# A change to a kernel

A Trainium2 kernel in Tile. Each change is traced through the code before it is run; then its result is given, and at the end why.

## The inputs

From the reference program:

~~~python
kernel_name = 'mk_perceiver_d1_seqx_r2_31ae89'
~~~

The reference program's inputs, by name, type and shape:

~~~text
x: float32 [16, 128, 512]
ctx_1024: float32 [16, 2048, 512]
L0_attn_Wq_down: float32 [512, 1024]
L0_attn_Wk_down: float32 [512, 1024]
L0_attn_Wv_down: float32 [512, 1024]
L0_attn_Wq_up_c: float32 [64, 16]
L0_attn_Wq_up_e: float32 [64, 16]
L0_attn_Wk_up_c: float32 [64, 16]
L0_attn_Wk_up_e: float32 [64, 16]
L0_attn_Wv_up: float32 [64, 32]
L0_attn_Wc: float32 [512, 512]
L0_ffn_Wr: float32 [8, 512]
L0_ffn_A: float32 [8, 64, 512]
L0_ffn_Bw: float32 [8, 512, 64]
~~~

## The kernel

This version passes the check below.

~~~python
import math
from contextlib import ExitStack
import numpy as np
import concourse.bass as bass
import concourse.tile as tile
from concourse import bacc, mybir
from concourse._compat import with_exitstack
from concourse.bass_utils import run_bass_kernel_spmd
F32 = mybir.dt.float32
I32 = mybir.dt.int32
U32 = mybir.dt.uint32
AF = mybir.ActivationFunctionType
ALU = mybir.AluOpType
AX = mybir.AxisListType
PSUM = bass.MemoryType.PSUM
P = 128
B, S, V, D = 16, 128, 2048, 512
H, L, DH = 16, 64, 32
DE = DH // 2
E, R = 8, 64
KC = D // P
VC = V // 512
HC = H // 4
TOP = 2
EPS = 1e-5
SCALE = 1.0 / math.sqrt(DH)
NEG = -1e30
C_ID, C_MASK, C_COS, C_SIN, C_BLK = 0, 128, 256, 384, 512
C_ONE, C_TWO, C_ONER, C_TWOR, C_RANK, C_P = 514, 515, 516, 517, 518, 519
C_N = 520
PARTNERS = [i ^ 1 for i in range(DH)]
def constants():
    c = np.zeros((P, C_N), np.float32)
    c[:, C_ID : C_ID + P] = np.eye(P)
    c[:, C_MASK : C_MASK + P] = np.where(np.tril(np.ones((S, S), bool)), 0.0, NEG)
    inv = (1.0 / np.float32(10000.0) ** (np.arange(0, DE, 2, dtype=np.float32) / DE)).astype(np.float32)
    freqs = np.arange(S, dtype=np.float32)[:, None] * inv[None, :]
    emb = np.concatenate((freqs, freqs), axis=-1)
    cos, sin = np.ones((DH, S), np.float32), np.zeros((DH, S), np.float32)
    cos[DE:] = np.cos(emb).T
    sin[DE:] = np.sin(emb).T * np.tile(np.array([-1.0, 1.0], np.float32), DE // 2)[:, None]
    c[:, C_COS : C_COS + S] = np.tile(cos, (4, 1))
    c[:, C_SIN : C_SIN + S] = np.tile(sin, (4, 1))
    c[:, C_BLK : C_BLK + 2] = np.arange(P)[:, None] // 32 % 2 == np.arange(2)[None, :]
    at = np.arange(P)
    c[:, C_ONE], c[:, C_TWO] = at < R, at >= R
    c[:, C_ONER], c[:, C_TWOR] = R * (at < R), R * (at >= R)
    c[:, C_RANK], c[:, C_P] = at % R, at
    return c
@with_exitstack
def perceiver_block(ctx: ExitStack, tc: tile.TileContext, io: dict, out: bass.AP):
    nc = tc.nc
    const = ctx.enter_context(tc.tile_pool(name="const", bufs=1))
    p1 = ctx.enter_context(tc.tile_pool(name="p1", bufs=1))
    p2 = ctx.enter_context(tc.tile_pool(name="p2", bufs=2))
    p3 = ctx.enter_context(tc.tile_pool(name="p3", bufs=3))
    p4 = ctx.enter_context(tc.tile_pool(name="p4", bufs=4))
    p5 = ctx.enter_context(tc.tile_pool(name="p5", bufs=5))
    ps_tr = ctx.enter_context(tc.tile_pool(name="ps_tr", bufs=3, space=PSUM))
    ps_sc = ctx.enter_context(tc.tile_pool(name="ps_sc", bufs=2, space=PSUM))
    ps_acc = ctx.enter_context(tc.tile_pool(name="ps_acc", bufs=3, space=PSUM))
    cst = const.tile([P, C_N], F32, name="cst")
    nc.gpsimd.dma_start(cst, io["consts"])
    ident = cst[:, C_ID : C_ID + P]
    ones = const.tile([P, P], F32, name="ones")
    nc.gpsimd.memset(ones, 1.0)
    mhalf = const.tile([P, 1], F32, name="mhalf")
    nc.gpsimd.memset(mhalf, -0.5)
    def matmul(*args, **kwargs):
        tc.keep_in_program_order(nc.tensor.matmul(*args, **kwargs))
    def transpose(*args):
        tc.keep_in_program_order(nc.tensor.transpose(*args))
    written = True
    def load(*args):
        dma = nc.sync.dma_start(*args)
        if written:
            tc.keep_in_program_order(dma)
    def bank(pool, tag, name):
        return pool.tile([P, 512], F32, tag=tag, name=name)
    def column(at):
        return cst[:, at : at + 1]
    def layernorm(src, name, n=P, tag="h"):
        stats = p2.tile([P, 6], F32, tag="stats", name=f"st_{name}")[:n]
        nc.vector.bn_stats(stats, src)
        mv = p2.tile([P, 2], F32, tag="mv", name=f"mv_{name}")[:n]
        nc.vector.bn_aggr(mv, stats)
        rstd = p2.tile([P, 1], F32, tag="rstd", name=f"rs_{name}")[:n]
        nc.gpsimd.tensor_scalar_add(rstd, mv[:, 1:2], EPS)
        nc.gpsimd.tensor_tensor(rstd, rstd, mhalf[:n], ALU.pow)
        h = (p2 if tag == "h" else p1).tile([P, D], F32, tag=tag, name=f"{tag}_{name}")[:n]
        nc.vector.tensor_scalar(h, src, mv[:, 0:1], rstd, ALU.subtract, ALU.mult)
        return h
    def transposed(src, dst, name, at=(0, 1, 2, 3)):
        tr = bank(ps_tr, "tr", f"tr_{name}")
        for c, i in enumerate(at):
            transpose(tr[:, c * P : (c + 1) * P], src[:, i * P : (i + 1) * P], ident)
        nc.scalar.copy(dst, tr.rearrange("p (c t) -> p c t", c=4))
    def turn(src, at, name):
        t = p5.tile([P, 4, P], F32, tag="pT", name=f"pT_{name}")
        transposed(src, t, f"p_{name}", at)
        return t
    w = {}
    def load_weight(n, tag="ctxT"):
        down[n] = []
        for g in range(2):
            t = p4.tile([P, 4, D], F32, tag=tag, name=f"down_{n}_{g}")
            load(
                t, io[f"W{n}_downT"][g * 512 : (g + 1) * 512].rearrange("(a p) c -> p a c", p=P)
            )
            down[n].append(t)
    up = const.tile([P, 3, DH], F32, name="up")
    down = {}
    def fold_products(i, n, g):
        banks = [bank(ps_acc, "acc", f"fold_{n}_{g}_{j}") for j in range(2)]
        for a in range(4):
            for j, ps in enumerate(banks):
                rows = slice(j * L, (j + 1) * L)
                matmul(
                    ps[a * DH : (a + 1) * DH, :], up[rows, i, :], down[n][g][rows, a, :],
                    start=True, stop=True,
                )
        folded = []
        for j, ps in enumerate(banks):
            t = p5.tile([P, D], F32, tag="pT", name=f"folded_{n}_{g}_{j}")
            (nc.vector.tensor_copy if j else nc.scalar.copy)(t, ps)
            folded.append(t)
        return folded
    def fold_turned(n, g, folded):
        if n not in w:
            w[n] = const.tile([P, KC, D], F32, name=f"w_{n}")
        by_head = w[n].rearrange("p c (g a j e) -> p c g a j e", g=2, a=4, j=2)
        for j, t in enumerate(folded):
            tr = bank(ps_tr, "tr", f"tr_fold_{n}_{g}_{j}")
            for c in range(KC):
                transpose(tr[:, c * P : (c + 1) * P], t[:, c * P : (c + 1) * P], ident)
            (nc.vector.tensor_copy if j else nc.scalar.copy)(
                by_head[:, :, g, :, j, :], tr.rearrange("p (c a e) -> p c a e", c=KC, a=4)
            )
    xs, turned_cts, cts = {}, {}, {}
    scores, firsts, values, lasts, routes = {}, {}, {}, {}, {}
    def load_x(b):
        xs[b] = p3.tile([P, D], F32, tag="x", name=f"x_{b}")
        load(xs[b], io["x"][b])
    def load_turned(b, vs=range(VC)):
        for v in vs:
            t = p4.tile([P, KC, 512], F32, tag="ctxT", name=f"ctxT_{b}_{v}")
            load(t, io["ctxT"][b, v])
            turned_cts.setdefault(b, []).append(t)
    def load_ctx(b, vs=range(VC)):
        for v in vs:
            t = p4.tile([P, 4, D], F32, tag="ctx", name=f"ctx_{b}_{v}")
            load(
                t, io["ctx"][b, v * 512 : (v + 1) * 512].rearrange("(p j) d -> p j d", j=4)
            )
            cts.setdefault(b, []).append(t)
    def score(b):
        h = layernorm(xs[b], f"1_{b}")
        yield
        hT = p2.tile([P, KC, S], F32, tag="hT1", name=f"hT1_{b}")
        transposed(h, hT, f"1_{b}")
        yield
        sc = p2.tile([P, V], F32, tag="sc", name=f"sc_{b}")
        mx = p2.tile([P, VC], F32, tag="mx", name=f"mx_{b}")
        for v, ct in enumerate(turned_cts.pop(b)):
            ps = bank(ps_sc, "sc", f"psc_{b}_{v}")
            for c in range(KC):
                matmul(ps, hT[:, c, :], ct[:, c, :], start=(c == 0), stop=(c == KC - 1))
            nc.vector.tensor_scalar(
                sc[:, v * 512 : (v + 1) * 512], ps, 1.0, None, ALU.mult, ALU.max,
                accum_out=mx[:, v : v + 1],
            )
            if v < VC - 1:
                yield
        nm = p2.tile([P, 1], F32, tag="nm", name=f"nm_{b}")
        nc.vector.tensor_reduce(nm, mx, AX.X, ALU.max, negate=True)
        den = p2.tile([P, 1], F32, tag="den", name=f"den_{b}")
        nc.scalar.activation(sc, sc, AF.Exp, bias=nm, accum_out=den)
        rden = p2.tile([P, 1], F32, tag="rden", name=f"rden_{b}")
        nc.vector.reciprocal(rden, den)
        scores[b] = (sc, rden)
        yield
    def attend(b):
        sc, rden = scores.pop(b)
        acc = bank(ps_acc, "acc", f"av_{b}")
        turned = [turn(sc, range(4 * i, 4 * i + 4), f"{b}_{i}") for i in range(2)]
        yield
        for v, ct in enumerate(cts.pop(b)):
            now = turned.pop(0)
            for j in range(4):
                matmul(
                    acc, now[:, j, :], ct[:, j, :],
                    start=(v == 0 and j == 0), stop=(v == VC - 1 and j == 3),
                )
            if v + 2 < VC:
                turned.append(turn(sc, range(4 * (v + 2), 4 * (v + 2) + 4), f"{b}_{v + 2}"))
            if v < VC - 1:
                yield
        x1 = p2.tile([P, D], F32, tag="x1", name=f"x1_{b}")
        nc.vector.scalar_tensor_tensor(x1, acc, rden, xs.pop(b), ALU.mult, ALU.add)
        firsts[b] = (x1, layernorm(x1, f"2_{b}"))
        yield
    def inner(b):
        x1, h = firsts.pop(b)
        hT = p1.tile([P, KC, S], F32, tag="hT2", name=f"hT2_{b}")
        transposed(h, hT, f"2_{b}")
        yield
        heads_first = {}
        for n in ("q", "k"):
            ps = bank(ps_acc, "acc", f"{n}_{b}")
            for m in range(HC):
                for c in range(KC):
                    matmul(
                        ps[:, m * P : (m + 1) * P], w[n][:, c, m * P : (m + 1) * P], hT[:, c, :],
                        start=(c == 0), stop=(c == KC - 1),
                    )
            partner = p1.tile([P, HC, S], F32, tag=f"{n}P", name=f"{n}P_{b}")
            nc.vector.stream_shuffle(partner.rearrange("p c t -> p (c t)"), ps, PARTNERS)
            t = p1.tile([P, HC, S], F32, tag=f"{n}T", name=f"{n}T_{b}")
            nc.vector.tensor_tensor(
                t, ps.rearrange("p (c t) -> p c t", c=HC),
                cst[:, None, C_COS : C_COS + S].to_broadcast([P, HC, S]), ALU.mult,
            )
            nc.gpsimd.tensor_tensor(
                partner, partner, cst[:, None, C_SIN : C_SIN + S].to_broadcast([P, HC, S]), ALU.mult
            )
            nc.vector.tensor_tensor(t, t, partner, ALU.add)
            heads_first[n] = t
            yield
        qT, kT = heads_first["q"], heads_first["k"]
        vv = p2.tile([P, D], F32, tag="vv", name=f"vv_{b}")
        ps = bank(ps_acc, "acc", f"v_{b}")
        for c in range(KC):
            matmul(ps, hT[:, c, :], w["v"][:, c, :], start=(c == 0), stop=(c == KC - 1))
        nc.scalar.copy(vv, ps)
        values[b] = (x1, vv)
        yield
        att = p1.tile([P, H, S], F32, tag="att", name=f"att_{b}")
        nmx = p2.tile([P, H], F32, tag="nmx", name=f"nmx_{b}")
        sm = p2.tile([P, H], F32, tag="sm", name=f"sm_{b}")
        rsm = p2.tile([P, H], F32, tag="rsm", name=f"rsm_{b}")
        kbs = []
        for c in range(HC):
            kb = p4.tile([P, 2, S], F32, tag="kb", name=f"kb_{b}_{c}")
            nc.vector.tensor_tensor(
                kb,
                kT[:, c : c + 1, :].to_broadcast([P, 2, S]),
                cst[:, C_BLK : C_BLK + 2, None].to_broadcast([P, 2, S]),
                ALU.mult,
            )
            kbs.append(kb)
        pss = [
            bank(pool, tag, f"pss_{b}_{tag}_{half}")
            for pool, tag in ((ps_sc, "sc"), (ps_acc, "acc")) for half in range(2)
        ]
        for c, kb in enumerate(kbs):
            for half in range(2):
                of = slice(half * 2 * DH, (half + 1) * 2 * DH)
                matmul(
                    pss[c // 2 * 2 + half][:, c % 2 * 2 * S : (c % 2 + 1) * 2 * S],
                    qT[of, c, :], kb[of].rearrange("p h t -> p (h t)"),
                    start=True, stop=True,
                )
        for group, ps in enumerate(pss):
            hs = slice(4 * group, 4 * group + 4)
            nc.vector.tensor_tensor(
                att[:, hs, :],
                ps.rearrange("p (h t) -> p h t", h=4),
                cst[:, None, C_MASK : C_MASK + S].to_broadcast([P, 4, S]),
                ALU.add,
            )
            nc.vector.tensor_reduce(nmx[:, hs], att[:, hs, :], AX.X, ALU.max)
            nc.vector.tensor_scalar_mul(nmx[:, hs], nmx[:, hs], -SCALE)
            for i in range(hs.start, hs.stop):
                nc.scalar.activation(
                    att[:, i, :], att[:, i, :], AF.Exp,
                    bias=nmx[:, i : i + 1], scale=SCALE, accum_out=sm[:, i : i + 1],
                )
            nc.vector.reciprocal(rsm[:, hs], sm[:, hs])
            nc.vector.tensor_tensor(
                att[:, hs, :], att[:, hs, :], rsm[:, hs, None].to_broadcast([P, 4, S]), ALU.mult
            )
        yield
        flat = att.rearrange("p h t -> p (h t)")
        def heads(c):
            first = c // 2 * 8 + c % 2 * 2
            return first, first + 1, first + 4, first + 5
        now = [turn(flat, heads(c), f"a_{b}_{c}") for c in range(HC)]
        yield
        acc = bank(ps_acc, "acc", f"y_{b}")
        for c in range(HC):
            for j in range(4):
                at = c * P + j * DH
                matmul(
                    acc[j * DH : (j + 1) * DH, c * P : (c + 1) * P],
                    vv[:, at : at + DH], now[c][:, j, :], start=True, stop=True,
                )
        yT = p1.tile([P, HC, S], F32, tag="yT", name=f"yT_{b}")
        nc.scalar.copy(yT, acc.rearrange("p (c t) -> p c t", c=HC))
        yield
        acc = bank(ps_acc, "acc", f"o_{b}")
        for c in range(HC):
            matmul(acc, yT[:, c, :], w["c"][:, c, :], start=(c == 0), stop=(c == HC - 1))
        x2 = p2.tile([P, D], F32, tag="x2", name=f"x2_{b}")
        nc.vector.tensor_tensor(x2, acc, x1, ALU.add)
        lasts[b] = (x2, layernorm(x2, f"3_{b}"))
        yield
    def small(b, n, tag, dtype=F32):
        return p2.tile([P, n], dtype, tag=f"g_{tag}", name=f"g_{tag}_{b}")
    def shares(b, first):
        share, part = small(b, E * KC, "share"), small(b, E, "part")
        share = share.rearrange("p (e c) -> p e c", e=E)
        nc.vector.tensor_tensor(
            share,
            w["r"].rearrange("p c e -> p e c"),
            first[:, None, :].to_broadcast([P, E, KC]),
            ALU.mult,
        )
        nc.vector.tensor_reduce(part, share, AX.X, ALU.add)
        return part
    def route(b, part):
        lg = bank(ps_tr, "tr", f"lg_{b}")
        matmul(lg[:, :E], ones, part, start=True, stop=True)
        z, top, best = small(b, E, "z"), small(b, 8, "top"), small(b, 8, "best", U32)
        nc.vector.tensor_copy(z, lg[:, :E])
        nc.vector.max(top, z)
        nc.vector.max_index(best, top, z)
        at, row, rows = small(b, TOP, "at"), small(b, 1, "row"), small(b, 1, "rows", I32)
        blocks = small(b, TOP, "blocks", I32)
        nc.vector.tensor_copy(at, best[:, :TOP])
        nc.vector.tensor_scalar(blocks, at, float(P), column(C_P), ALU.mult, ALU.add)
        nc.vector.tensor_scalar(row, at[:, 1:2], column(C_TWOR), column(C_RANK), ALU.mult, ALU.add)
        nc.vector.scalar_tensor_tensor(rows, at[:, 0:1], column(C_ONER), row, ALU.mult, ALU.add)
        each = p1.tile([P, TOP, KC * R], F32, tag="each", name=f"each_{b}")
        for i in range(TOP):
            nc.gpsimd.indirect_dma_start(
                each[:, i, :], None, io["A"],
                bass.IndirectOffsetOnAxis(ap=blocks[:, i : i + 1], axis=0),
            )
        wb = p2.tile([P, D], F32, tag="wb", name=f"wb_{b}")
        nc.gpsimd.indirect_dma_start(
            wb, None, io["BT"], bass.IndirectOffsetOnAxis(ap=rows, axis=0)
        )
        wa = p2.tile([P, KC, TOP, R], F32, tag="wa", name=f"wa_{b}")
        nc.gpsimd.tensor_copy(
            wa.rearrange("p c i r -> p i c r"), each.rearrange("p i (c r) -> p i c r", c=KC)
        )
        wa = wa.rearrange("p c i r -> p c (i r)")
        nm, ex, dn, gate = small(b, 1, "nm"), small(b, 1, "ex"), small(b, 1, "dn"), small(b, 1, "gate")
        nc.vector.tensor_scalar_mul(nm, top[:, 0:1], -1.0)
        nc.scalar.activation(ex, top[:, 1:2], AF.Exp, bias=nm)
        nc.vector.tensor_scalar_add(dn, ex, 1.0)
        nc.vector.reciprocal(dn, dn)
        nc.vector.tensor_scalar(gate, ex, column(C_TWO), column(C_ONE), ALU.mult, ALU.add)
        nc.vector.tensor_scalar(gate, gate, dn, None, ALU.mult)
        routes[b] = (wa, wb, gate)
    def early(b):
        x1, vv = values[b]
        def column_of(row, name):
            tr = bank(ps_tr, "tr", f"tr_{name}")
            for c in range(KC):
                matmul(tr[:, c : c + 1], row[:, c * P : (c + 1) * P], ones[:1, :1], start=True, stop=True)
            return tr[:, :KC]
        column = column_of(vv[:1, :], f"v0_{b}")
        v0 = small(b, KC, "v0")
        nc.vector.tensor_copy(v0, column)
        yield
        acc = bank(ps_acc, "acc", f"o0_{b}")
        for c in range(KC):
            matmul(acc[:1, :], v0[:, c : c + 1], w["c"][:, c, :], start=(c == 0), stop=(c == KC - 1))
        row = p1.tile([1, D], F32, tag="row", name=f"row_{b}")
        nc.vector.tensor_tensor(row, acc[:1, :], x1[:1, :], ALU.add)
        h = layernorm(row, f"row_{b}", 1, "hrow")
        yield
        part = shares(b, column_of(h, f"row_{b}"))
        yield
        route(b, part)
        yield
    def experts(b):
        x2, h = lasts.pop(b)
        res = p2.tile([P, D], F32, tag="res", name=f"res_{b}")
        nc.gpsimd.tensor_tensor(res, x2, h, ALU.add)
        hT = p2.tile([P, KC, S], F32, tag="hT3", name=f"hT3_{b}")
        transposed(h, hT, f"3_{b}")
        yield
        if b not in routes:
            route(b, shares(b, hT[:, :, 0]))
            yield
        wa, wb, gate = routes.pop(b)
        ps = bank(ps_acc, "acc", f"mid_{b}")
        for c in range(KC):
            matmul(ps[:, :S], wa[:, c, :], hT[:, c, :], start=(c == 0), stop=(c == KC - 1))
        mid = p2.tile([P, S], F32, tag="mid", name=f"mid_{b}")
        nc.scalar.activation(mid, ps[:, :S], AF.Copy, scale=gate)
        yield
        o = p2.tile([P, D], F32, tag="o", name=f"out_{b}")
        n = D // 2 if b == B - 1 else D
        for at in range(0, D, n):
            cols = slice(at, at + n)
            ps = bank(ps_acc, "acc", f"ffn_{b}_{at}")
            matmul(ps[:, cols], mid, wb[:, cols], start=True, stop=True)
            nc.vector.tensor_tensor(o[:, cols], ps[:, cols], res[:, cols], ALU.add)
            (nc.sync if b == B - 1 else nc.gpsimd).dma_start(out[b][:, cols], o[:, cols])
        yield
    gens = {}
    def step(kind, b, n=1):
        if not 0 <= b < B:
            return
        if (kind, b) not in gens:
            gens[kind, b] = kind(b)
        for _ in range(n):
            next(gens[kind, b])
    load_x(0)
    load_turned(0, [0])
    load_x(1)
    load_turned(0, [1, 2, 3])
    for v in range(VC):
        load_turned(1, [v])
        load_ctx(0, [v])
    load(up, io["up"])
    step(score, 0, 5)
    step(score, 1, 2)
    step(score, 0)
    step(score, 1, 3)
    load_weight("q")
    load_weight("k")
    step(attend, 0, 2)
    step(score, 1)
    load_weight("v", "ctx")
    step(attend, 0, 3)
    load_x(2)
    step(score, 2)
    load_ctx(1, [0, 1])
    load_turned(2)
    load_ctx(1, [2, 3])
    w["c"] = const.tile([P, KC, D], F32, name="w_c")
    load(w["c"], io["Wc"].rearrange("(c p) n -> p c n", p=P))
    w["r"] = const.tile([P, KC, E], F32, name="w_r")
    load(w["r"], io["WrT"].rearrange("(c p) n -> p c n", p=P))
    halves = [(i, n, g) for i, n in enumerate(("q", "k", "v")) for g in range(2)]
    ready = None
    for i, n, g in halves:
        folded = fold_products(i, n, g)
        if ready:
            fold_turned(*ready)
        ready = (n, g, folded)
    step(inner, 0)
    fold_turned(*ready)
    written = False
    for b in range(B - 2):
        if 2 < b + 2 < B:
            load_turned(b + 2)
        step(inner, b, 2)
        step(experts, b - 1)
        step(score, b + 2)
        step(inner, b)
        step(experts, b - 1)
        step(score, b + 2, 3)
        step(attend, b + 1)
        step(inner, b)
        step(attend, b + 1, 2)
        step(score, b + 2)
        step(attend, b + 1)
        step(inner, b)
        step(attend, b + 1)
        if b + 2 < B:
            load_ctx(b + 2)
        if b + 3 < B:
            load_x(b + 3)
        step(inner, b)
        step(experts, b - 1)
        step(inner, b)
        step(inner, b + 1)
        step(experts, b - 1)
        step(score, b + 3)
    y, z = B - 2, B - 1
    step(inner, y, 2)
    step(experts, y - 1)
    step(inner, y)
    step(experts, y - 1)
    step(attend, z, 5)
    step(inner, y)
    step(experts, y - 1)
    step(inner, z)
    step(experts, y - 1)
    step(inner, z, 3)
    step(inner, y)
    step(early, z)
    step(inner, y)
    step(inner, z)
    step(inner, y)
    step(early, z)
    step(experts, y)
    step(inner, z)
    step(early, z)
    step(experts, y)
    step(inner, z)
    step(early, z)
    step(inner, z)
    step(experts, y, 2)
    step(experts, z, 3)
def up_weights(p):
    up = [np.concatenate((p[f"W{n}_up_c"], p[f"W{n}_up_e"]), axis=1) for n in ("q", "k")]
    up = np.stack(up + [p["Wv_up"]], axis=1)
    return np.concatenate((up, up))
def kernel(**inputs):
    def laid(a):
        return np.ascontiguousarray(a)
    p = {k.removeprefix("L0_attn_").removeprefix("L0_ffn_"): np.asarray(v) for k, v in inputs.items()}
    arrays = {
        "x": laid(p["x"]),
        "ctx": laid(p["ctx_1024"]),
        "ctxT": laid(
            p["ctx_1024"].reshape(B, VC, P, 4, KC, P).transpose(0, 1, 5, 4, 3, 2)
        ).reshape(B, VC, P, KC, 512),
        "Wq_downT": laid(p["Wq_down"].T),
        "Wk_downT": laid(p["Wk_down"].T),
        "Wv_downT": laid(p["Wv_down"].T),
        "up": laid(up_weights(p)),
        "Wc": laid(p["Wc"]),
        "WrT": laid(p["Wr"].T),
        "A": laid(p["A"].reshape(E, R, KC, P).transpose(0, 3, 2, 1)).reshape(E * P, KC * R),
        "BT": laid(p["Bw"].transpose(0, 2, 1).reshape(E * R, D)),
        "consts": constants(),
    }
    nc = bacc.Bacc("TRN2", target_bir_lowering=False, num_devices=1)
    io = {
        n: nc.dram_tensor(f"in_{n}_dram", a.shape, F32, kind="ExternalInput").ap()
        for n, a in arrays.items()
    }
    out = nc.dram_tensor("out_0_dram", (B, S, D), F32, kind="ExternalOutput").ap()
    with tile.TileContext(nc) as tc:
        perceiver_block(tc, io, out)
    r = run_bass_kernel_spmd(nc, [{f"in_{n}_dram": a for n, a in arrays.items()}], core_ids=[0])
    return r.results[0]["out_0_dram"]
~~~

## The check

Each version is built for the chip and then run in the instruction-level simulator with its race detector on. The run must end, and the outputs must be finite and agree with the reference within bounds. A version can fail by a data race, a semaphore race, a deadlock, NaN or inf, wrong values, a read of memory that it has not written, or a refusal by the build. The simulator fills memory that was never written with NaN and refuses most reads of bytes that still belong to an earlier tile. Tile gives a tile its slot at its first write; tiles of one tag take their slots in the order in which the code first writes them, while other ready work may be reordered; a deadlock over slots is found when the kernel is built.

## Change 1, to the kernel above

~~~diff
--- before.py
+++ after.py
@@ -159,40 +159,63 @@
         hT = p2.tile([P, KC, S], F32, tag="hT1", name=f"hT1_{b}")
         transposed(h, hT, f"1_{b}")
         yield
-        sc = p2.tile([P, V], F32, tag="sc", name=f"sc_{b}")
-        mx = p2.tile([P, VC], F32, tag="mx", name=f"mx_{b}")
+        sc = p2.tile([P, VC, 4, S], F32, tag="sc", name=f"sc_{b}")
+        mx = p1.tile([P, 4, S], F32, tag="mx", name=f"mx_{b}")
         for v, ct in enumerate(turned_cts.pop(b)):
-            ps = bank(ps_sc, "sc", f"psc_{b}_{v}")
-            for c in range(KC):
-                matmul(ps, hT[:, c, :], ct[:, c, :], start=(c == 0), stop=(c == KC - 1))
-            nc.vector.tensor_scalar(
-                sc[:, v * 512 : (v + 1) * 512], ps, 1.0, None, ALU.mult, ALU.max,
-                accum_out=mx[:, v : v + 1],
-            )
+            ps = bank(ps_sc, "sc", f"psc_{b}_{v}").rearrange("p (j t) -> p j t", j=4)
+            for j in range(4):
+                for c in range(KC):
+                    matmul(
+                        ps[:, j, :], ct[:, c, j * P : (j + 1) * P], hT[:, c, :],
+                        start=(c == 0), stop=(c == KC - 1),
+                    )
+            nc.scalar.copy(sc[:, v], ps)
+            if v:
+                nc.vector.tensor_tensor(mx, ps, mx if v > 1 else sc[:, 0], ALU.max)
             if v < VC - 1:
                 yield
+        def halved(t, op):
+            nc.vector.tensor_tensor(t[:, :2], t[:, :2], t[:, 2:], op)
+            nc.vector.tensor_tensor(t[:, 0], t[:, 0], t[:, 1], op)
+            return t[:, 0]
+        most = halved(mx, ALU.max)
+        yield
+        tr = bank(ps_tr, "tr", f"tr_m_{b}")
+        transpose(tr[:, :S], most, ident)
         nm = p2.tile([P, 1], F32, tag="nm", name=f"nm_{b}")
-        nc.vector.tensor_reduce(nm, mx, AX.X, ALU.max, negate=True)
-        den = p2.tile([P, 1], F32, tag="den", name=f"den_{b}")
-        nc.scalar.activation(sc, sc, AF.Exp, bias=nm, accum_out=den)
-        rden = p2.tile([P, 1], F32, tag="rden", name=f"rden_{b}")
-        nc.vector.reciprocal(rden, den)
-        scores[b] = (sc, rden)
+        nc.vector.tensor_reduce(nm, tr[:, :S], AX.X, ALU.max, negate=True)
+        diag = p1.tile([P, S], F32, tag="diag", name=f"diag_{b}")
+        nc.vector.tensor_scalar(diag, ident, nm, None, ALU.mult)
+        yield
+        spread = bank(ps_tr, "tr", f"spread_{b}")
+        matmul(spread[:, :S], ones, diag, start=True, stop=True)
+        for v in range(VC):
+            nc.vector.tensor_tensor(
+                sc[:, v], sc[:, v], spread[:, None, :S].to_broadcast([P, 4, S]), ALU.add
+            )
+            nc.scalar.activation(sc[:, v], sc[:, v], AF.Exp)
+        sums = p1.tile([P, 4, S], F32, tag="mx", name=f"sums_{b}")
+        for v in range(1, VC):
+            nc.vector.tensor_tensor(sums, sc[:, v], sums if v > 1 else sc[:, 0], ALU.add)
+        part = p2.tile([P, S], F32, tag="part", name=f"part_{b}")
+        nc.vector.tensor_tensor(sums[:, :2], sums[:, :2], sums[:, 2:], ALU.add)
+        nc.vector.tensor_tensor(part, sums[:, 0], sums[:, 1], ALU.add)
+        scores[b] = (sc, part)
         yield
     def attend(b):
-        sc, rden = scores.pop(b)
+        sc, part = scores.pop(b)
         acc = bank(ps_acc, "acc", f"av_{b}")
-        turned = [turn(sc, range(4 * i, 4 * i + 4), f"{b}_{i}") for i in range(2)]
-        yield
         for v, ct in enumerate(cts.pop(b)):
-            now = turned.pop(0)
             for j in range(4):
                 matmul(
-                    acc, now[:, j, :], ct[:, j, :],
+                    acc, sc[:, v, j, :], ct[:, j, :],
                     start=(v == 0 and j == 0), stop=(v == VC - 1 and j == 3),
                 )
-            if v + 2 < VC:
-                turned.append(turn(sc, range(4 * (v + 2), 4 * (v + 2) + 4), f"{b}_{v + 2}"))
+            if v == 0:
+                den = bank(ps_tr, "tr", f"den_{b}")
+                matmul(den[:, :1], part, ones[:, :1], start=True, stop=True)
+                rden = p2.tile([P, 1], F32, tag="rden", name=f"rden_{b}")
+                nc.vector.reciprocal(rden, den[:, :1])
             if v < VC - 1:
                 yield
         x1 = p2.tile([P, D], F32, tag="x1", name=f"x1_{b}")
@@ -420,13 +443,21 @@
     step(score, 0, 5)
     step(score, 1, 2)
     step(score, 0)
-    step(score, 1, 3)
+    step(score, 1)
+    step(score, 0)
+    step(score, 1)
+    step(score, 0)
+    step(score, 1)
     load_weight("q")
     load_weight("k")
-    step(attend, 0, 2)
+    step(attend, 0)
+    step(score, 1)
+    step(attend, 0)
     step(score, 1)
     load_weight("v", "ctx")
-    step(attend, 0, 3)
+    step(attend, 0)
+    step(score, 1)
+    step(attend, 0)
     load_x(2)
     step(score, 2)
     load_ctx(1, [0, 1])
@@ -455,12 +486,12 @@
         step(inner, b)
         step(experts, b - 1)
         step(score, b + 2, 3)
-        step(attend, b + 1)
         step(inner, b)
         step(attend, b + 1, 2)
         step(score, b + 2)
         step(attend, b + 1)
         step(inner, b)
+        step(score, b + 2)
         step(attend, b + 1)
         if b + 2 < B:
             load_ctx(b + 2)
@@ -469,6 +500,7 @@
         step(inner, b)
         step(experts, b - 1)
         step(inner, b)
+        step(score, b + 2)
         step(inner, b + 1)
         step(experts, b - 1)
         step(score, b + 3)
@@ -477,8 +509,9 @@
     step(experts, y - 1)
     step(inner, y)
     step(experts, y - 1)
-    step(attend, z, 5)
+    step(attend, z, 2)
     step(inner, y)
+    step(attend, z, 2)
     step(experts, y - 1)
     step(inner, z)
     step(experts, y - 1)
~~~

### Trace

1. Hunks in order.
 - `score`: `sc` becomes `[P, VC, 4, S]` (p2, tag `sc`). `mx` becomes `[P, 4, S]` in p1, one buffer. Score matmuls swap operands. `halved`, a transpose into ps_tr, `diag` (p1), a `spread` bank, an exp per chunk, `sums` (p1, tag `mx` again) and `part` (p2) are new.
 - `attend`: turns are removed, `sc[:, v, j, :]` becomes the stationary operand, and a `den` bank (ps_tr) and `rden` are added.
 - Prologue: the steps of `score` 0 and 1 and `attend` 0 are interleaved anew.
 - Loop: one `attend` step is removed and two `score(b+2)` steps are added.
 - Tail: `attend` z is split 2 + 2.

2. Generator counts. `score` now yields after layernorm, hT, v=0, v=1, v=2, v=3 with `halved`, the transpose part, and the spread part: 8. `attend` yields 3 + 1 = 4.
 - Prologue: score 0 gets 5+1+1+1 = 8, score 1 gets 2+1+1+1+1+1+1 = 8, attend 0 gets 4, score 2 gets 1.
 - Loop b=0: score 2 gets 1+3+1+1+1 = 7 more, which is 8; attend 1 gets 2+1+1 = 4; score 3 then starts. A middle trip is the same.
 - Last trip b=13: score 15 ends and score 16 is skipped by `if not 0 <= b < B`. Tail attend 15 gets 2+2 before `step(inner, z)`.
 No StopIteration, and `scores.pop` always follows its assignment.

3. Does the transposed layout agree with ctx? `ctxT` is transposed to (b, v, d, c, j, p), so column j*128+p is ctx row v*512+4p+j. The ctx tile rearranges `(p j) d -> p j d`, the same row. `ps[:, j, :]` is then [ctx p, token t], and `sc[:, v, j, :]` with `ct[:, j, :]` contracts over p. The values match.

4. Is the maximum right? `mx` starts at v=1 as max(ps, `sc[:, 0]`), and `sc[:, 0]` was written by `nc.scalar.copy` at v=0. v=2 and v=3 fold in. `halved` takes 4 to 2 to 1. The transpose puts tokens on partitions and `nm` is the negated maximum. `ones` times `diag` gives nm[t] on every partition, so exp receives score minus max. `den` is part transposed times ones, the sum per token on its own partition. The algebra holds.

5. Are the operands legal? Every matmul output is at most 512 fp32 in one bank. The four j groups share a bank, each with `start=True`; each group ends before the next opens, so clearing the bits loses no open partial sum, per the Trainium skill's PSUM page. `tensor_tensor` from PSUM takes one PSUM input each time (`ps` with SBUF, `spread` with SBUF). The ScalarE copy and VectorE read of one bank are serialized by Tile. No objection here.

6. Space, in bytes per partition, since it is close.
 - const: 2080+512+32+384+32768+128 = 35904.
 - p1: hrow, hT2, yT, each, row at 2048 (10240), qP/kP/qT/kT 8192, att 8192, mx 2048, diag 512 = 29184.
 - p2: ten 2048 tiles, sc 8192, mid 512, part 512 = 29696; small tags about 896; doubled, 61184.
 - p3 6144; p4 32768+32768+4096 = 69632; p5 10240.
 - Total 212288. The Trainium skill's SBUF page leaves about 208 KiB. It fits by about 500 bytes.

7. Can the single `mx` slot serve `mx_0`, `mx_1` and `sums_0` in the new prologue? Order by code:
 - `step(score, 0, 5)`: `mx_0` is first written at v=1.
 - `step(score, 1, 2)`: layernorm, hT.
 - `step(score, 0)`: v=3, `halved`.
 - `step(score, 1)`: v=0; `mx_1` has its tile() call, no write.
 - `step(score, 0)`: `transpose(tr[:, :S], most, ident)`, last read of `mx_0`.
 - `step(score, 1)`: v=1; `nc.vector.tensor_tensor(mx, ps, ...)` first writes `mx_1`, taking the slot `mx_0` gave up.
 - `step(score, 0)`: spread; `sums = p1.tile([P, 4, S], F32, tag="mx", ...)` is first written here.
 So `sums_0` is third in the tag and must have the slot after `mx_1` gives it up.

8. When does `mx_1` let go? Its accessors are v=1, v=2, v=3, `halved`, and the transpose `tr_m_1`. After the steps above come `step(score, 1)` (v=2), the weight loads, `step(attend, 0)`, `step(score, 1)` (v=3, `halved`), `step(attend, 0)`, `step(score, 1)` (`tr_m_1`). So v=3 and `tr_m_1` follow the first attend step in code.

9. Does that attend step need `sums_0`? At v == 0 it issues `matmul(den[:, :1], part, ones[:, :1], ...)`. `part_0` is written from `sums[:, 0], sums[:, 1]`, so yes. Could TensorE do score 1's v=3 and `tr_m_1` first? Both helpers call `tc.keep_in_program_order(...)`, so all matmuls and transposes stay in code order: `den_0` precedes v=3's matmuls and `tr_m_1`.

10. The cycle: `den_0` needs `part_0`; that needs `sums_0`; that needs the slot held by `mx_1`; its release needs `tr_m_1`; that stands behind `den_0` on TensorE. Could `sums_0` take the slot before `mx_1`? First writes within a tag follow the code, and `mx_1` is written one step earlier. Could reordering on VectorE or ScalarE help? The blocking edge is TensorE's kept order. With `bufs=1` there is no second slot. The cycle closes on every schedule.

11. Other places, briefly.
 - In the loop, score(b+2) ends before score(b+3) reaches v=1, so `mx` then `sums` run in sequence and the slot is no trouble there.
 - `diag` has one buffer, read only by its `spread` matmul before the next `diag` is written.
 - ps_tr's three slots each free after one reader.
 - `sc` with two buffers: `sc_2` is first written in the loop, after attend 0 is done.
 No second fault appears.

12. Weighing: values, shapes, step counts and space all close. The one fault is the slot cycle in the prologue, certain whatever the schedule, and met while the kernel is being built. The forecast is a deadlock over tag `mx`.

Verdict before the run: it deadlocks (chance of passing: 4 in 100).

### Result

The version deadlocked.

~~~text
DeadlockException: Deadlock detected!
Tile sums_0_284 (needed by I-285, InstTensorTensor from kernel.py::199) is waiting for a slot of tag 'mx' of pool 'p1' (bufs=1); all of that tag's slots are held by mx_1_230.
Tile down_k_1_316 (needed by I-317, InstDMACopy from kernel.py::75) is waiting for a slot of tag 'ctxT' of pool 'p4' (bufs=4); all of that tag's slots are held by ctxT_1_3_113, down_k_0_314, down_q_0_310, down_q_1_312.
If the tiles on a line above must be live at the same time, raise bufs= for their tag or give some of them another tag.
  line 564, in kernel: with tile.TileContext(nc) as tc:
~~~

## Trying a fix

Steps 7 to 10 found this fault: `sums_0_284` waits for the one `mx` slot, held by `mx_1_230`. `down_k_1_316` waiting on `ctxT_1_3_113` is its consequence. `sums_0` must finish before `mx_1` starts, so score 0's spread step must precede score 1's v=1 step.

~~~diff
--- before.py
+++ after.py
@@ -446,6 +446,6 @@
     step(score, 1)
     step(score, 0)
+    step(score, 0)
     step(score, 1)
-    step(score, 0)
     step(score, 1)
     load_weight("q")
~~~

The `mx` tag is now written as `mx_0`, `sums_0`, `mx_1`, `sums_1`; `part_0` frees the slot before `mx_1`, with nothing needed from score 1's later work. `den_0` then waits for no later TensorE instruction. Generator counts stay at 8, 8 and 4, and space stays at 212288 bytes. PSUM slots drain in code order, including the tail with `av_15` live. The remaining risk is a hidden fault behind the build stop. Chance of passing: 89 in 100.

The patched version passed the check.

The pass confirms that the new step order removes the deadlock, and that values and space hold; the patched version was not run on a chip. The patch cures the fault for the check. It gives up no overlap of `mx_1` with `sums_0`: with one slot the two tiles cannot be live together in either order. The try's "must precede" is too strong: moving `step(attend, 0)` behind score 1's transpose step also breaks the printed cycle, though no run tested that.

## Why change 1 failed

The deciding rule comes from the stated check and the code: a slot goes at first write, in code order within a tag, and `tc.keep_in_program_order` holds every matmul and transpose in code order. Before the change, `mx` had two buffers in `p2`, no `sums` tile shared its tag, and no later score work had to release a slot for `attend` 0.

On a chip. The build stops while the instructions are being ordered, so no program exists and nothing reaches a chip.

The trace in hindsight. Steps 7 to 10 decided it, and they hold: the tag order, the late release of `mx_1`, and the kept order on TensorE. Step 11 is false where it says "ps_tr's three slots each free after one reader": the `spread` bank is read by VC = 4 `tensor_tensor` adds, though this does not touch the cycle. The recounts of 8 score steps, 4 attend steps and 212288 bytes stand. The first run stopped in the build, before any value was computed; the patched version passed, which bears out steps 3 and 4 on values and the finding of no second fault. The `ctxT` line of the message was not foreseen.

To carry over. When interleaved work shares the slots of one tag, list the tag's first writes in code order, and check that no use of a tile that must give up its slot waits, through data or through an engine's kept order, for an instruction that needs the tile waiting for that slot.
